# A change to a kernel

A Trainium2 kernel in raw Bass. Each change is traced through the code before it is run; then its result is given, and at the end why.

## The inputs

The reference program's inputs, by name, type and shape:

~~~text
x: float32 [6250, 128]
src: int32 [200000]
dst: int32 [200000]
L0_gnn_kernel: float32 [256, 128]
L0_gnn_bias: float32 [128]
L1_gnn_Wq: float32 [128, 128]
L1_gnn_bq: float32 [128]
L1_gnn_Wk: float32 [128, 128]
L1_gnn_bk: float32 [128]
L1_gnn_Wv: float32 [128, 128]
L1_gnn_bv: float32 [128]
L1_gnn_gamma: float32 [128]
L1_gnn_beta: float32 [128]
~~~

## The kernel

This version passes the check below. Parts that the changes do not touch are left out, as marked.

~~~python
from contextlib import ExitStack
import numpy as np
import concourse.bass as bass
from concourse import mybir
P = 128
FP32 = mybir.dt.float32
BF16 = mybir.dt.bfloat16
FP16 = mybir.dt.float16
I32 = mybir.dt.int32
ALU = mybir.AluOpType
ACT = mybir.ActivationFunctionType
AX = mybir.AxisListType
N_NODES = 6250
N_EDGES = 200000
# ... lines 15 to 18 left out
BINS = -(-N_NODES // P)
# ... lines 20 to 25 left out
T = 122
CHUNKS = -(-COLS // T)
BLK = 8
JS = 16
RB = 4
RANK_GROUPS = -(-BINS // RB)
PB = 6
OB = 42
ROWLEN = RB * T
BIG = 32768
# ... lines 36 to 42 stand in the diff
INC = G * groups0(0) + 2
# ... lines 44 to 48 left out
W0 = D + 1
# ... lines 50 to 63 stand in the diff
NODE_STEPS = -(-BINS // NT)
class Count:
    def __init__(self, sem):
        self.sem, self.n = sem, 0
    def inc(self, ins, by=1):
        ins.then_inc(self.sem, by)
        self.n += by
        return self.n
def build(nc, x, src, dst, k0, b0, wq, bq, wk, bk, wv, bv, gamma, beta, out):
    def sb(name, shape, dt):
        return nc.sbuf_tensor(name, shape, dt).__enter__()
    def sbp(phase, name, shape, dt):
        return phase.enter_context(nc.sbuf_tensor(name, shape, dt))
    def sem(name):
        return nc.semaphore(name).__enter__()
# ... lines 79 to 85 stand in the diff
    kv_d = dram("kv_table", [NODE_SLOTS, 2 * D], FP32)
    bank = [nc.psum_tensor(f"bank{i}", [P, 512], FP32).__enter__() for i in range(8)]
# ... lines 88 to 96 left out
    wT = sb("wT", [P, 3, D], FP32)
# ... lines 98 to 104 stand in the diff
    lb = sbp(sorting, "lb", [P, CHUNKS, BINS + 1], FP32)
    ones_b = sbp(sorting, "ones_b", [P, P], FP16)
    earlier = sbp(sorting, "earlier", [P, P], FP16)
    rank_w = sbp(sorting, "rank_w", [P, P], FP16)
# ... lines 109 to 127 stand in the diff
        src_i = sbp(phase, "src_i", [P, COLS], I32)
        dst_e = sbp(phase, "dst_e", [P, COLS], I32)
# ... lines 130 to 135 left out
        with nc.Block() as block:
            c_pool = Count(sem("s_const"))
            @block.sync
            def _(sp):
                sp.wait_ge(s_pad, 2)
                with nc.allow_non_contiguous_dma("the last edges, one to a partition"):
                    for a, t in ((src, src_i), (dst, dst_e)):
                        sp.dma_start(t[:, 0:FULL], a[0:FULL * P].rearrange("(p c) -> p c", c=FULL))\
                          .then_inc(s_edge, 16)
                        sp.dma_start(t[0:TAIL, FULL:FULL + 1],
                                     a[FULL * P:N_EDGES].rearrange("(p c) -> p c", c=1)).then_inc(s_edge, 16)
                sp.wait_ge(s_xpad, 1)
                head = (BINS - 1) * P
                sp.dma_start(xs0[:, 0:BINS - 1, :],
                             x[0:head, :].rearrange("(n p) f -> p n f", p=P)).then_inc(s_x, 16)
                sp.dma_start(xs0[0:LAST_NODES, BINS - 1, :], x[head:N_NODES, :]).then_inc(s_x, 16)
            @block.scalar
            def _(a):
                for i, w in enumerate((wq, wk, wv)):
                    a.dma_start(wn[:, i, :], w).then_inc(s_wl, 16)
                a.dma_start(k0_s[:, :, :], k0.rearrange("(t p) f -> p t f", p=P)).then_inc(s_wl, 16)
                a.wait_ge(s_wl, 16 * 4)
            @block.gpsimd
            def _(g):
# ... lines 160 to 167 left out
                c_pool.inc(g.affine_select(out=earlier[:, :], in_=earlier[:, :], compare_op=ALU.is_gt, fill=0.0,
                                           base=0, pattern=[[1, P]], channel_multiplier=-1))
                g.memset(zeros, 0.0).then_inc(s_zset, 1)
# ... lines 171 to 177 stand in the diff
            def _(v):
# ... lines 179 to 201 left out
    with ExitStack() as phase:
# ... lines 203 to 211 stand in the diff
        rows = sbp(phase, "rows", [2 * RANK_GROUPS, 2, RB, T], FP16)
        posg = table("posg", [RANK_GROUPS, T], FP32)
# ... lines 214 to 228 left out
        te_i = table("te_i", [BINS - 1], I32)
        te = table("te", [BINS - 1], FP32)
        cmp = table("cmp", [2, BINS - 1], FP32)
        cuts = table("cuts", [2], FP32)
# ... lines 233 to 240 stand in the diff
        slot_row = sbp(phase, "slot_row", [1, 2, INC], I32)
        bin0_row = sbp(phase, "bin0_row", [1, 2, INC], I32)
        away = table("away", [2, G, P], BF16)
        oh0 = table("oh0", [OHR, G, P], BF16)
        hn = table("hn", [2, 2, D], FP32)
# ... lines 246 to 269 stand in the diff
        s_wTr = sem("s_wTr")
# ... lines 271 to 287 left out
        s_lb = sem("s_lb")
        s_lbr = sem("s_lbr")
# ... lines 290 to 293 left out
        s_rank = sem("s_rank")
# ... lines 295 to 301 left out
        s_vTs = sem("s_vTs")
        s_inc = sem("s_inc")
# ... lines 304 to 308 left out
        s_m0 = sem("s_m0")
# ... lines 310 to 316 stand in the diff
        share = lambda i, n: bins_of[i * RANK_GROUPS // n:(i + 1) * RANK_GROUPS // n] if i < n else []
# ... lines 318 to 329 left out
        stage_at = lambda n, j: 1 + 3 * n // 2 + 2 * j
# ... lines 331 to 336 left out
        with nc.Block() as block:
            @block.sync
            def _(sp):
                sp.wait_ge(s_zset, 1)
# ... lines 341 to 350 stand in the diff
                        sp.wait_ge(s_row[k % 2], 16 * (k // 2))
                    sp.dma_start(base_d[k % 2, :, 0:BINS, 0:m].rearrange("l b t -> b l t"), hl[:, k % 2, :, 0:m])\
                      .then_inc(s_bw[k % 2], 16)
                    sp.wait_ge(s_bw[k % 2], 16 * (k // 2 + 1))
                    if k >= 2:
                        sp.wait_ge(s_rank, RANK_GROUPS * (k - 1))
# ... lines 357 to 362 stand in the diff
                sp.wait_ge(s_bw2, 16)
            @block.gpsimd
            def _(g):
# ... lines 366 to 377 left out
                c.inc(g.affine_select(out=sel[:, :, :], in_=sel[:, :, :], compare_op=ALU.not_equal,
                                      fill=1.0, base=-RANK_GROUPS, pattern=[[-1, RANK_GROUPS], [0, P]],
                                      channel_multiplier=1))
                c.inc(g.affine_select(out=rank_w[:, :], in_=earlier[:, :], compare_op=ALU.not_equal,
# ... lines 382 to 388 stand in the diff
                hk_view = hk_d.rearrange("(n p) f -> p n f", p=P)
# ... lines 390 to 395 left out
                for k in range(CHUNKS):
                    g.wait_ge(s_dst, k + 1)
                    for m, (a, b) in enumerate(lots_of(k)):
                        if tile0[k] + b - 1 >= RING0:
                            g.wait_ge(s_m0, last_use(*where(tile0[k] + b - 1 - RING0)) + 1)
                        for t in range(a, b):
# ... lines 402 to 415 stand in the diff
                iota_p = bank[3][:, 0:P]
                def one_hot(o, io, numbers):
# ... lines 418 to 420 left out
                def bins_one_hot(k, parts=range(3)):
                    lots = pieces(tiles_of(k), OB)
                    if k >= 2 and parts[0] == 0:
                        v.wait_ge(s_rank, RANK_GROUPS * (k - 1))
# ... lines 425 to 435 left out
                                ins.then_inc(s_oh, 1)
# ... lines 437 to 457 stand in the diff
                                          op0=ALU.arith_shift_right))
                    c.inc(v.tensor_scalar(out=hl_i[:, 1, 0:m], in0=base_i[:, 0:m], scalar1=P - 1, scalar2=None,
# ... lines 460 to 464 left out
                def ranks(k, lot):
                    m = tiles_of(k)
                    for b0, b1 in lot:
                        r = RANK_GROUPS * k + b0 // RB
                        v.wait_ge(s_rank, r + 1)
# ... lines 470 to 502 left out
                def values(q):
# ... lines 504 to 511 left out
                    v.tensor_tensor(
                        out=val[:, q % 2, :, :, 0:b - a],
                        in0=pw[:, :, :, a:b].rearrange("p l w t -> p (l w) t").unsqueeze(2).to_broadcast(shape),
                        in1=oh_j[:, :, a:b].unsqueeze(1).to_broadcast(shape), op=ALU.mult).then_inc(s_val, 1)
                def slots(k):
                    v.wait_ge(s_low, k + 1)
                    after(v, c)
                    v.scalar_tensor_tensor(out=vv[:, :], in0=bank[4][:, P:2 * P], scalar=1024.0, in1=low[:, :],
                                           op0=ALU.mult, op1=ALU.add).then_inc(s_v, 1)
# ... lines 521 to 523 left out
                    v.tensor_scalar(out=dst0[:, k % 2, :], in0=v_i[:, :], scalar1=8191, scalar2=None,
# ... lines 525 to 551 stand in the diff
                    c.inc(v.tensor_scalar(out=lohi[:, :], in0=cuts[:, :], scalar1=tcol[:, 0:1], scalar2=None,
# ... lines 553 to 556 left out
                    after(v, c)
# ... lines 558 to 564 stand in the diff
                    after(v, c)
                    c.inc(v.tensor_scalar(out=vt_i[:, :], in0=vt_i[:, :], scalar1=13, scalar2=None,
                                          op0=ALU.arith_shift_right))
                    after(v, c)
                    v.tensor_copy(rT[:, :], vt_i[:, :]).then_inc(s_inc, 1)
                def cut_rows(k):
# ... lines 571 to 580 stand in the diff
                regs = {}
                def add(k, g):
# ... lines 583 to 597 left out
                def split_rest(u):
# ... lines 599 to 602 left out
                    v.scalar_tensor_tensor(out=rest[:, u % 4, 0:m, :], in0=acc[:, 2 * u:2 * u + m, 0:D], scalar=0.5,
                                           in1=hk3[:, 2 * u % (2 * LOT):2 * u % (2 * LOT) + m, 0:D],
                                           op0=ALU.mult, op1=ALU.subtract).then_inc(s_rest, 1)
                def split_low(u):
# ... lines 607 to 609 left out
                    v.tensor_tensor(out=hk3[:, s, 2 * D:3 * D], in0=rest[:, u % 4, 0:m, :], in1=hk3[:, s, D:2 * D],
                                    op=ALU.subtract).then_inc(s_lo, 1)
                def pair(u):
                    if 0 <= u - 3 < PAIRS:
# ... lines 614 to 678 stand in the diff
                        c.inc(v.bn_stats(out=stats[:, n, :], in_=xs0[:, n, :]))
# ... lines 680 to 685 left out
                def scale():
# ... lines 687 to 689 left out
                    v.scalar_tensor_tensor(out=nbias[:, :], in0=mv[:, :, 0], scalar=-1.0, in1=rstd[:, :],
                                           op0=ALU.mult, op1=ALU.mult).then_inc(s_ln0, 1)
# ... lines 692 to 705 left out
                for i in range(step0[1]):
                    if i + 1 < step0[1]:
                        values(i + 1)
# ... lines 709 to 714 stand in the diff
# ... lines 715 to 722 left out
                for k in range(1, CHUNKS + 1):
                    n = len(pieces(tiles_of(k), PB)) if k < CHUNKS else 0
                    for g in range(turn_groups(k)):
                        if g < groups0(k - 1):
                            add(k - 1, g)
                        for i in step_at(g, n):
# ... lines 729 to 737 left out
                            if i == 8 and k + 2 < CHUNKS:
# ... lines 739 to 744 stand in the diff
# ... lines 745 to 747 left out
                        if n and g == stage_at(n, 3):
# ... lines 749 to 756 stand in the diff
                    m = tiles_of(k)
# ... lines 758 to 764 left out
                def prefix(k):
                    m = tiles_of(k)
                    t.wait_ge(s_cntb, k + 1)
                    t.matmul(bank[2][0:BINS, 0:m + 1], cnt_b[0:m, :], earlier[0:m, 0:m + 1], start=True, stop=True)\
# ... lines 769 to 778 stand in the diff
                        r = RANK_GROUPS * k + b0 // RB
# ... lines 780 to 785 left out
                        t.matmul(o, sel[:, b0 // RB, :], rows[:, k % 2, 0:b1 - b0, 0:m],
                                 start=False, stop=True).then_inc(s_rank, 1)
# ... lines 788 to 803 left out
                def cut(k):
                    t.wait_ge(s_inc, k + 1)
# ... lines 806 to 812 stand in the diff
# ... lines 813 to 864 left out
                for i in range(step0[1]):
# ... lines 866 to 871 stand in the diff
# ... lines 872 to 876 left out
                for k in range(1, CHUNKS + 1):
                    n = len(pieces(tiles_of(k), PB)) if k < CHUNKS else 0
                    for g in range(turn_groups(k)):
                        if g < groups0(k - 1):
                            sums(k - 1, g)
                        for i in step_at(g, n):
# ... lines 883 to 887 left out
                            if i == 6 and k + 2 < CHUNKS:
# ... lines 889 to 894 stand in the diff
                            cut(k)
            @block.scalar
            def _(a):
# ... lines 898 to 906 left out
# ... lines 907 to 913 stand in the diff
# ... lines 914 to 999 left out
    with ExitStack() as phase:
# ... lines 1001 to 1024 left out
        s_left = sem("s_left")
# ... lines 1026 to 1041 stand in the diff
                def update(k):
# ... lines 1043 to 1188 left out
            def _(sp):
                sp.wait_ge(s_xpad2, 1)
                head = (BINS - 1) * P
                sp.dma_start(xs[:, 0:BINS - 1, :],
                             x[0:head, :].rearrange("(n p) f -> p n f", p=P)).then_inc(s_x2, 16)
                sp.dma_start(xs[0:LAST_NODES, BINS - 1, :], x[head:N_NODES, :]).then_inc(s_x2, 16)
                sp.dma_start(bin_row[:, :], bin_d.rearrange("(a n) -> a n", a=1)).then_inc(s_bin, 16)
                kv_view = kv_d.rearrange("(n p) f -> p n f", p=P)
                for k in range(NODE_STEPS):
                    sp.wait_ge(s_qkv, k * NT + nt(k))
                    if k:
                        sp.wait_ge(s_left, k)
                    sp.dma_start(kv_view[:, cut(k), :], qkv[:, k % 4, 0:nt(k), D:3 * D])\
                      .then_inc(s_kvw[k % 4], 16)
                sp.wait_ge(s_bin, 16)
                for i in range(4):
                    sp.wait_ge(s_kvw[i], 16 * len(range(i, NODE_STEPS, 4)))
    by_head = lambda t: t.rearrange("p n (h d) -> p n h d", d=HEAD_DIM)
    with ExitStack() as phase:
        nat = vT
# ... lines 1209 to 1215 left out
        ohT = sbp(phase, "ohT", [P, 2, G * P], BF16)
# ... lines 1217 to 1224 stand in the diff
        s_i1 = sem("s_i1")
# ... lines 1226 to 1235 left out
        s_s = sem("s_s")
# ... lines 1237 to 1247 stand in the diff
                    r = u % RING1
                    g.wait_ge(s_di, min((u * G + G - 1) // (4 * P), len(quads) - 1) + 1)
                    if u >= RING1:
                        g.wait_ge(s_wgh, u - RING1 + 1)
                    for i in range(G):
                        t = u * G + i
                        g.indirect_dma_start(out=kv[:, r, i, :], out_offset=None, in_=kv_d,
                                             in_offset=bass.IndirectOffsetOnAxis(dst_i[:, t:t + 1], 0))\
                         .then_inc(s_gk[r], 16)
# ... lines 1257 to 1378 left out
            def _(t):
# ... lines 1380 to 1404 left out
                def sums(u):
# ... lines 1406 to 1409 left out
                    for i in range(G):
                        ins = t.matmul(bank[4 + u % 2][:, i * W:(i + 1) * W], oh_f[:, u % 4, i, :],
# ... lines 1412 to 1418 stand in the diff
                t.wait_ge(s_r1, len(quads))
# ... lines 1420 to 1441 left out
            def _(a):
                def root(k):
                    a.wait_ge(s_var2, k + 1)
                    a.activation(rstd[:, cut(k)], rstd[:, cut(k)], ACT.Sqrt).then_inc(s_root2, 1)
                def normal(k):
                    a.wait_ge(s_ln2, k + 1)
                    for n in range(k * NT, k * NT + nt(k)):
                        ins = a.activation(o1[:, n, :], o1[:, n, :], ACT.Identity, scale=rstd[:, n:n + 1],
                                           bias=nbias[:, n:n + 1])
                    ins.then_inc(s_z, 1)
                for k in range(NODE_STEPS + 1):
                    if k < NODE_STEPS:
                        root(k)
                    if k:
                        normal(k - 1)
# ... lines 1457 to 1499 left out
            def _(sp):
                body = out[0:(BINS - 1) * P, :].rearrange("(n p) f -> p n f", p=P)
                for k in range(NODE_STEPS):
                    sp.wait_ge(s_fin, k + 1)
                    if k < NODE_STEPS - 1:
                        sp.dma_start(body[:, cut(k), :], o1[:, cut(k), :]).then_inc(s_out, 16)
                sp.dma_start(out[(BINS - 1) * P:N_NODES, :], o1[0:LAST_NODES, BINS - 1, :]).then_inc(s_out, 16)
                sp.wait_ge(s_out, 16 * NODE_STEPS)
# ... lines 1508 to 1522 left out
~~~

## The check

Each version is built for the chip and then run in the instruction-level simulator with its race detector on. The run must end, and the outputs must be finite and agree with the reference within bounds. A version can fail by a data race, a semaphore race, a deadlock, NaN or inf, wrong values, a read of memory that it has not written, or a refusal by the build. The simulator fills memory that was never written with NaN and refuses most reads of bytes that still belong to an earlier tile.

## Change 1, to the kernel above

~~~diff
--- before.py
+++ after.py
@@ -36,7 +36,7 @@
 tiles_of = lambda k: min(T, COLS - k * T)
 pieces = lambda n, m: [(a, min(a + m, n)) for a in range(0, n, m)]
 G = 3
-slot_tiles = lambda k: -(-((tiles_of(k) * P + BINS * (BLK - 1)) // BLK) // JS)
+slot_tiles = lambda k: -(-(min((k + 1) * T * P, N_EDGES) - k * T * P) // P)
 cuts0 = lambda k: slot_tiles(k) + BINS - 1
 groups0 = lambda k: -(-cuts0(k) // G)
 members = lambda k, g: min(G, cuts0(k) - g * G)
@@ -50,14 +50,16 @@
 PAIRS = -(-BINS // 2)
 LOT = 8
 LOTS = -(-BINS // LOT)
-TILES = (N_EDGES + CHUNKS * BINS * (BLK - 1) + BINS * (P - 1)) // P
+TILES = (N_EDGES + BINS * (P - 1)) // P
+RUN = T * P
+CAPT = -(-(N_EDGES + RUN + P) // P)
+LOCAL = P * P + RUN
+RUN_LOT = 12
 GROUPS = -(-TILES // G)
 TT = 13
 SLOT_TILES = TT * P
-DUMP = SLOT_TILES * JS
-CHUNK_BLOCKS = P * JS
 assert GROUPS * G <= SLOT_TILES and slot_tiles(0) + 1 <= P
-EARLY = 2
+assert SLOT_TILES - N_EDGES // P <= P
 REGS = 24
 RING1 = 8
 NT = 4
@@ -79,7 +81,8 @@
     def after(v, c, n=None):
         v.wait_ge(c.sem, c.n if n is None else n)
     dram = lambda name, shape, dt: nc.dram_tensor(name, shape, dt, kind="Internal").ap()
-    sorted_d = dram("sorted_blocks", [DUMP + CHUNKS * CHUNK_BLOCKS, BLK], FP32)
+    local_d = dram("sorted_chunk", [2, LOCAL], FP32)
+    bins_d = dram("slots_by_bin", [(BINS * CAPT + P) * P], FP32)
     base_d = dram("tile_bases", [2, 2, RANK_GROUPS * RB, T], FP16)
     bin_d = dram("bin_of_tile", [SLOT_TILES], I32)
     hk_d = dram("hk_table", [NODE_SLOTS, ROW], BF16)
@@ -98,7 +101,7 @@
     acc = sb("acc", [P, BINS, W], FP32)
     placed = ExitStack()
     vT = sbp(placed, "vT", [P, CHUNKS, P], FP32)
-    dest = sbp(placed, "dest", [P, CHUNKS, JS], I32)
+    nat_row = sbp(placed, "nat_row", [P, TT], I32)
     sorting = ExitStack()
     bin_b = sbp(sorting, "bin_b", [P, COLS], FP16)
     pcs = sbp(sorting, "pcs", [P, 2, COLS], FP16)
@@ -109,19 +112,20 @@
     sel = sbp(sorting, "sel", [2 * RANK_GROUPS, RANK_GROUPS, P], FP16)
     iota_b = sbp(sorting, "iota_b", [P, BINS, OB], FP16)
     iota_l = sbp(sorting, "iota_l", [P, P], FP16)
-    block_id = sbp(sorting, "block_id", [P, JS], FP32)
     tcol = sbp(sorting, "tcol", [P, 1], FP32)
+    tcol_less = sbp(sorting, "tcol_less", [P, 1], FP32)
     tcol_b = sbp(sorting, "tcol_b", [P, 1], BF16)
     iota_i = sbp(sorting, "iota_i", [P, INC], FP32)
     iota_256 = sbp(sorting, "iota_256", [P, INC], FP32)
-    dump_at = sbp(sorting, "dump_at", [P, CHUNKS], FP32)
+    bin_at = sbp(sorting, "bin_at", [P, BINS], FP32)
     tile_id = sbp(sorting, "tile_id", [P, TT], FP32)
     got = sbp(sorting, "got", [P, RING0, ROW], BF16)
     xs0 = got[:, :, :].rearrange("p a b -> p (a b)")[:, 0:2 * BINS * D].bitcast(FP32)\
         .rearrange("p (n f) -> p n f", f=D)
     s_zero = sem("s_zero")
     s_x = sem("s_x")
-    s_sc = [sem(f"s_sc{i}") for i in range(2)]
+    quads = pieces(TT, 4)
+    s_nat = [sem(f"s_nat{i}") for i in range(len(quads))]
     zeros = vT[:, :, :].rearrange("p a b -> p (a b)")
     zero_h = zeros[0:2 * RANK_GROUPS, 0:ROWLEN // 2].bitcast(FP16)
     with ExitStack() as phase:
@@ -171,7 +175,7 @@
                 c_pool.inc(g.memset(acc[:, :, D:W0], 1.0))
                 iota(iota_l[:, :], pattern=[[1, P]], base=0, channel_multiplier=0)
                 iota(iota1[:, :], pattern=[[1, P]], base=1, channel_multiplier=0)
-                iota(block_id[:, :], pattern=[[1, JS]], base=0, channel_multiplier=JS)
+                iota(tcol_less[:, :], pattern=[[1, 1]], base=-1, channel_multiplier=1)
                 iota(tcol[:, :], pattern=[[1, 1]], base=0, channel_multiplier=1)
                 after(g, c_pool)
             @block.vector
@@ -203,9 +207,15 @@
         table = lambda name, shape, dt: sbp(phase, name, [P] + shape, dt)
         oh = table("oh", [2, BINS, T], FP16)
         cnt_b = table("cnt_b", [BINS], FP16)
-        nbc_i = sbp(phase, "nbc_i", [BINS, 1], I32)
-        nbc = sbp(phase, "nbc", [BINS, 1], FP16)
-        lbs = sbp(phase, "lbs", [BINS, 1], FP32)
+        n_of = sbp(phase, "n_of", [BINS, 1], I32)
+        nbc_i = sbp(phase, "nbc_i", [BINS, 2], I32)
+        nbc = sbp(phase, "nbc", [BINS, 2], FP16)
+        lbs = sbp(phase, "lbs", [BINS, CHUNKS], FP32)
+        lbs_i = sbp(phase, "lbs_i", [BINS, 1], I32)
+        lb2_i = sbp(phase, "lb2_i", [BINS, 2], I32)
+        lb2 = sbp(phase, "lb2", [BINS, 2], FP32)
+        at_tile = sbp(phase, "at_tile", [BINS, 2, P], FP16)
+        from_slot = sbp(phase, "from_slot", [BINS, P], FP16)
         base_i = sbp(phase, "base_i", [BINS, T], I32)
         hl_i = sbp(phase, "hl_i", [BINS, 2, T], I32)
         hl = sbp(phase, "hl", [BINS, 2, 2, T], FP16)
@@ -233,8 +243,6 @@
         lohi = table("lohi", [2], FP32)
         since = table("since", [INC], FP32)
         pick = table("pick", [INC], BF16)
-        reach = table("reach", [JS, BINS + 1], FP32)
-        binb = table("binb", [JS], FP32)
         binT = table("binT", [BLK, JS], BF16)
         negx = table("negx", [2, INC], FP32)
         slot_f = sbp(phase, "slot_f", [1, INC], I32)
@@ -246,24 +254,20 @@
         hT = table("hT", [2, 2, P], FP32)
         rest = table("rest", [4, 2, D], FP32)
         hk3 = table("hk3", [2 * LOT, ROW], BF16)
-        spare = oh[:, :, :, :].rearrange("p a b t -> p (a b t)").bitcast(FP32)
-        def late(i, n, m):
-            a = i * CHUNKS * (BINS + 1)
-            return spare[:, a:a + n * m].rearrange("p (n m) -> p n m", m=m)
-        nb = late(0, CHUNKS, BINS)
-        nbT = late(1, BINS, CHUNKS)
-        mask2 = late(2, BINS, CHUNKS)
-        incl2 = late(3, BINS, CHUNKS)
-        delta = late(4, CHUNKS, BINS + 1)
-        dd = late(5, CHUNKS, BINS + 1)
+        reach = oh[:, :, :, :].rearrange("p a b t -> p (a b t)").bitcast(FP32)[:, 0:TT * BINS]\
+            .rearrange("p (n m) -> p n m", m=BINS)
+        cum = table("cum", [BINS], FP32)
+        nb = table("nb", [BINS], FP32)
+        run_row = sbp(phase, "run_row", [1, 2, 2, BINS], I32)
+        end_row = sbp(phase, "end_row", [1, BINS], I32)
         tl_i = table("tl_i", [BINS], I32)
         tl = table("tl", [BINS], FP32)
         tend = table("tend", [BINS], FP32)
-        tb = table("tb", [BINS], FP32)
-        tb16 = table("tb16", [BINS], FP32)
+        step_b = table("step_b", [BINS], FP32)
+        ones_t = table("ones_t", [BINS], FP32)
         bt_f = table("bt_f", [TT], FP32)
         bt_i = table("bt_i", [TT], I32)
-        moved = table("moved", [JS], FP32)
+        moved = table("moved", [TT], FP32)
         s_more = sem("s_more")
         s_num = sem("s_num")
         s_wT = sem("s_wT")
@@ -310,7 +314,14 @@
         s_a0 = sem("s_a0")
         s_btab = sem("s_btab")
         s_bw2 = sem("s_bw2")
-        s_dest = sem("s_dest")
+        s_bof = sem("s_bof")
+        s_bins = sem("s_bins")
+        s_runs = sem("s_runs")
+        s_loc = [sem(f"s_loc{i}") for i in range(2)]
+        s_cp = [sem(f"s_cp{i}") for i in range(2)]
+        s_ends = sem("s_ends")
+        s_end = sem("s_end")
+        s_nrow = sem("s_nrow")
         steps = [(k, a, b) for k in range(CHUNKS) for a, b in pieces(tiles_of(k), PB)]
         step0 = [sum(len(pieces(tiles_of(i), PB)) for i in range(k)) for k in range(CHUNKS + 1)]
         bins_of = pieces(BINS, RB)
@@ -341,10 +352,13 @@
                 for i in range(2):
                     sp.dma_start(base_d[i, :, :, :].rearrange("l (g b) t -> (l g) (b t)", b=RB), zero_h)\
                       .then_inc(s_zero, 16)
-                sp.dma_start(sorted_d[0:DUMP, :].rearrange("(p c) w -> p (c w)", p=P), zeros)\
-                  .then_inc(s_zero, 16)
-                sp.wait_ge(s_zero, 48)
-                for k in range(CHUNKS):
+                for i in range(2):
+                    sp.dma_start(local_d[i, P * P:LOCAL].rearrange("(p c) -> p c", c=P), zeros[0:T, 0:P])\
+                      .then_inc(s_zero, 16)
+                slots_at = bins_d.rearrange("(r c) -> r c", c=P)
+                sp.dma_start(slots_at[BINS * CAPT:BINS * CAPT + P, :], zeros[:, 0:P]).then_inc(s_zero, 16)
+                sp.wait_ge(s_zero, 16 * 5)
+                def base_rows(k):
                     m = tiles_of(k)
                     sp.wait_ge(s_base, k + 1)
                     if k >= 2:
@@ -357,6 +371,40 @@
                     sp.dma_start(rows[:, k % 2, :, :].rearrange("q b t -> q (b t)"),
                                  base_d[k % 2, :, :, :].rearrange("l (g b) t -> (l g) (b t)", b=RB))\
                       .then_inc(s_row[k % 2], 16)
+                def numbers(row, top):
+                    _, regs = nc.values_load_multi_w_load_instructions(
+                        row, engines=[mybir.EngineType.SP], min_val=0, max_val=top,
+                        skip_runtime_bounds_check_because="counts of at most N_EDGES edges, beside a bin's start")
+                    return regs
+                def append_runs(k):
+                    sp.wait_ge(s_vTs, k + 1)
+                    if k >= 2:
+                        sp.wait_ge(s_cp[k % 2], 16 * BINS * (k // 2))
+                    sp.dma_start(local_d[k % 2, 0:P * P].rearrange("(p c) -> p c", c=P), vT[:, k, :])\
+                      .then_inc(s_loc[k % 2], 16)
+                    sp.wait_ge(s_loc[k % 2], 16 * (k // 2 + 1))
+                    sp.wait_ge(s_runs, k + 1)
+                    if k:
+                        sp.wait_ge(s_cp[(k - 1) % 2], 16 * BINS * ((k - 1) // 2 + 1))
+                    for a, b in pieces(BINS, RUN_LOT):
+                        begin = numbers(run_row[0:1, k % 2, 0, a:b], RUN)
+                        to = numbers(run_row[0:1, k % 2, 1, a:b], (BINS - 1) * CAPT * P + N_EDGES)
+                        for i in range(b - a):
+                            sp.dma_start(bins_d[bass.ds(to[i], RUN)], local_d[k % 2, bass.ds(begin[i], RUN)])\
+                              .then_inc(s_cp[k % 2], 16)
+                base_rows(0)
+                base_rows(1)
+                for k in range(CHUNKS):
+                    if k + 2 < CHUNKS:
+                        base_rows(k + 2)
+                    append_runs(k)
+                sp.wait_ge(s_ends, 1)
+                sp.wait_ge(s_cp[(CHUNKS - 1) % 2], 16 * BINS * ((CHUNKS - 1) // 2 + 1))
+                for a, b in pieces(BINS, 2 * RUN_LOT):
+                    to = numbers(end_row[0:1, a:b], (BINS - 1) * CAPT * P + N_EDGES)
+                    for i in range(b - a):
+                        sp.dma_start(bins_d[bass.ds(to[i], P)], bins_d[BINS * CAPT * P:BINS * CAPT * P + P])\
+                          .then_inc(s_end, 16)
                 sp.wait_ge(s_btab, 1)
                 with nc.allow_non_contiguous_dma("one tile's bin to a partition"):
                     sp.dma_start(bin_d.rearrange("(c p) -> p c", p=P), bt_i[:, :]).then_inc(s_bw2, 16)
@@ -382,7 +430,7 @@
                                       fill=float(BIG), base=0, pattern=[[-1, P]], channel_multiplier=1))
                 c.inc(g.tensor_copy(identb[:, :], ident[:, :]))
                 c.inc(g.tensor_copy(tcol_b[:, :], tcol[:, :]))
-                iota(dump_at[:, :], pattern=[[CHUNK_BLOCKS, CHUNKS]], base=DUMP, channel_multiplier=0)
+                iota(bin_at[:, :], pattern=[[CAPT, BINS]], base=0, channel_multiplier=0)
                 iota(tile_id[:, :], pattern=[[P, TT]], base=0, channel_multiplier=1)
                 after(g, c)
                 g.sem_inc(s_more, 1)
@@ -402,14 +450,15 @@
                             g.indirect_dma_start(out=got[:, (tile0[k] + t) % RING0, :], out_offset=None, in_=hk_d,
                                                  in_offset=bass.IndirectOffsetOnAxis(dst0[:, k % 2, t:t + 1], 0))\
                              .then_inc(s_g[(lot0[k] + m) % GSEMS], 16)
-                g.wait_ge(s_zero, 48)
-                for k in range(EARLY):
-                    g.wait_ge(s_dest, k + 1)
-                    for j in range(JS):
-                        g.indirect_dma_start(out=sorted_d,
-                                             out_offset=bass.IndirectOffsetOnAxis(dest[:, k, j:j + 1], 0),
-                                             in_=vT[:, k, j * BLK:(j + 1) * BLK], in_offset=None)\
-                         .then_inc(s_sc[k % 2], 16)
+                g.wait_ge(s_zero, 16 * 5)
+                g.wait_ge(s_nrow, 1)
+                g.wait_ge(s_end, 16 * BINS)
+                g.wait_ge(s_inc, CHUNKS)
+                for i, (a, b) in enumerate(quads):
+                    for j in range(a, b):
+                        g.indirect_dma_start(out=vT[:, j, :], out_offset=None, in_=bins_d.rearrange("(r c) -> r c", c=P),
+                                             in_offset=bass.IndirectOffsetOnAxis(nat_row[:, j:j + 1], 0))\
+                         .then_inc(s_nat[i], 16)
             @block.vector
             def _(v):
                 c = Count(sem("s_v2"))
@@ -437,21 +486,21 @@
                 def block_counts(k):
                     m = tiles_of(k)
                     v.wait_ge(s_pre, k + 1)
-                    c.inc(v.tensor_scalar(out=nbc_i[:, :], in0=bank[2][0:BINS, m:m + 1], scalar1=float(BLK - 1),
-                                          scalar2=None, op0=ALU.add))
-                    after(v, c)
-                    c.inc(v.tensor_scalar(out=nbc_i[:, :], in0=nbc_i[:, :], scalar1=3, scalar2=None,
-                                          op0=ALU.arith_shift_right))
+                    c.inc(v.tensor_copy(n_of[:, :], bank[2][0:BINS, m:m + 1]))
+                    after(v, c)
+                    c.inc(v.tensor_scalar(out=nbc_i[:, 0:1], in0=n_of[:, :], scalar1=P - 1, scalar2=None,
+                                          op0=ALU.bitwise_and))
+                    c.inc(v.tensor_scalar(out=nbc_i[:, 1:2], in0=n_of[:, :], scalar1=P * P - P, scalar2=None,
+                                          op0=ALU.bitwise_and))
                     after(v, c)
                     v.tensor_copy(nbc[:, :], nbc_i[:, :]).then_inc(s_nb, 1)
                 def bases(k):
                     m = tiles_of(k)
                     v.wait_ge(s_lb, k + 1)
                     c.inc(v.tensor_copy(lb[:, k, :], bank[2][:, P:P + BINS + 1]))
-                    v.tensor_scalar(out=lbs[:, :], in0=bank[2][0:BINS, 192:193], scalar1=float(BLK), scalar2=None,
-                                    op0=ALU.mult).then_inc(s_lbr, 1)
+                    v.tensor_copy(lbs[:, k:k + 1], bank[2][0:BINS, 192:193]).then_inc(s_lbr, 1)
                     v.wait_ge(s_lbr, k + 1)
-                    v.tensor_scalar(out=base_i[:, 0:m], in0=bank[2][0:BINS, 0:m], scalar1=lbs[:, 0:1],
+                    v.tensor_scalar(out=base_i[:, 0:m], in0=bank[2][0:BINS, 0:m], scalar1=lbs[:, k:k + 1],
                                     scalar2=None, op0=ALU.add).then_inc(s_pread, 1)
                     v.wait_ge(s_pread, k + 1)
                     c.inc(v.tensor_scalar(out=hl_i[:, 0, 0:m], in0=base_i[:, 0:m], scalar1=7, scalar2=None,
@@ -525,27 +574,34 @@
                                     op0=ALU.bitwise_and).then_inc(s_dst, 1)
                 def incidences(k):
                     after(v, c)
-                    c.inc(v.tensor_scalar(out=te_i[:, :], in0=lb[:, k, 1:BINS], scalar1=float(JS - 1), scalar2=None,
+                    c.inc(v.tensor_scalar(out=te_i[:, :], in0=lb[:, k, 1:BINS], scalar1=float(P - 1), scalar2=None,
                                           op0=ALU.add))
-                    shape = [P, JS, BINS - 1]
-                    c.inc(v.tensor_tensor(out=reach[:, :, 0:BINS - 1],
-                                          in0=block_id[:, :].unsqueeze(2).to_broadcast(shape),
-                                          in1=lb[:, k, 1:BINS].unsqueeze(1).to_broadcast(shape), op=ALU.is_ge))
-                    after(v, c)
-                    c.inc(v.tensor_scalar(out=te_i[:, :], in0=te_i[:, :], scalar1=4, scalar2=None,
+                    c.inc(v.tensor_copy(lbs_i[:, :], lbs[:, k:k + 1]))
+                    after(v, c)
+                    c.inc(v.tensor_scalar(out=te_i[:, :], in0=te_i[:, :], scalar1=7, scalar2=None,
                                           op0=ALU.arith_shift_right))
-                    c.inc(v.tensor_reduce(out=binb[:, :], in_=reach[:, :, 0:BINS - 1], axis=AX.X, op=ALU.add))
+                    c.inc(v.tensor_scalar(out=lb2_i[:, 0:1], in0=lbs_i[:, :], scalar1=7, scalar2=None,
+                                          op0=ALU.arith_shift_right))
+                    c.inc(v.tensor_scalar(out=lb2_i[:, 1:2], in0=lbs_i[:, :], scalar1=P - 1, scalar2=None,
+                                          op0=ALU.bitwise_and))
                     after(v, c)
                     c.inc(v.tensor_scalar(out=te[:, :], in0=te_i[:, :], scalar1=-1.0, scalar2=0.0,
                                           op0=ALU.add, op1=ALU.max))
-                    c.inc(v.tensor_scalar(out=binb[:, :], in0=binb[:, :], scalar1=tcol[:, 0:1], scalar2=256.0,
-                                          op0=ALU.add, op1=ALU.mult))
-                    after(v, c)
+                    c.inc(v.tensor_copy(lb2[:, :], lb2_i[:, :]))
+                    after(v, c)
+                    if k:
+                        v.wait_ge(s_bins, k)
+                    c.inc(v.tensor_scalar(out=at_tile[:, 0, :], in0=iota_l[0:BINS, :], scalar1=lb2[:, 0:1], scalar2=None,
+                                          op0=ALU.is_equal))
+                    c.inc(v.tensor_scalar(out=at_tile[:, 1, :], in0=iota_l[0:BINS, :], scalar1=lb2[:, 0:1], scalar2=None,
+                                          op0=ALU.is_gt))
+                    v.tensor_scalar(out=from_slot[:, :].rearrange("p (w j) -> p w j", j=JS),
+                                    in0=iota_l[0:BINS, :].rearrange("p (j w) -> p w j", w=BLK), scalar1=lb2[:, 1:2],
+                                    scalar2=None, op0=ALU.is_ge).then_inc(s_bof, 1)
                     c.inc(v.tensor_scalar(out=cmp[:, 0, :], in0=te[:, :], scalar1=tcol[:, 0:1], scalar2=None,
                                           op0=ALU.is_lt))
                     c.inc(v.tensor_scalar(out=cmp[:, 1, :], in0=te[:, :], scalar1=tcol[:, 0:1], scalar2=None,
                                           op0=ALU.is_le))
-                    c.inc(v.tensor_copy(binT[:, :, :], binb[:, :].unsqueeze(1).to_broadcast([P, BLK, JS])))
                     after(v, c)
                     c.inc(v.tensor_reduce(out=cuts[:, :], in_=cmp[:, :, :], axis=AX.X, op=ALU.add))
                     after(v, c)
@@ -558,7 +614,25 @@
                     c.inc(v.scalar_tensor_tensor(out=pick[:, :], in0=iota_i[:, :], scalar=lohi[:, 1:2],
                                                  in1=since[:, :], op0=ALU.is_le, op1=ALU.mult))
                     after(v, c)
+                def runs(k):
+                    c.inc(v.tensor_tensor(out=nb[:, :], in0=lb[:, k, 1:BINS + 1], in1=lb[:, k, 0:BINS],
+                                          op=ALU.subtract))
+                    if k >= 2:
+                        v.wait_ge(s_cp[k % 2], 16 * BINS * (k // 2))
+                    c.inc(v.tensor_copy(run_row[:, k % 2, 0, :], lb[0:1, k, 0:BINS]))
+                    if k == 0:
+                        c.inc(v.memset(cum[:, :], 0.0))
+                        c.inc(v.tensor_scalar(out=bin_at[:, :], in0=bin_at[:, :], scalar1=float(P), scalar2=None,
+                                              op0=ALU.mult))
+                    after(v, c)
+                    v.tensor_tensor(out=run_row[:, k % 2, 1, :], in0=cum[0:1, :], in1=bin_at[0:1, :], op=ALU.add)\
+                     .then_inc(s_runs, 1)
+                    v.wait_ge(s_runs, k + 1)
+                    c.inc(v.tensor_tensor(out=cum[:, :], in0=cum[:, :], in1=nb[:, :], op=ALU.add))
                 def rows_of_slots(k):
+                    v.wait_ge(s_bins, k + 1)
+                    c.inc(v.tensor_scalar(out=binT[:, :, :].rearrange("p w j -> p (w j)"), in0=bank[2][:, 384:384 + P],
+                                          scalar1=tcol_less[:, 0:1], scalar2=256.0, op0=ALU.add, op1=ALU.mult))
                     v.wait_ge(s_vTs, k + 1)
                     c.inc(v.tensor_copy(vt_i[:, :].rearrange("p (w j) -> p w j", j=JS),
                                         vT[:, k, :].rearrange("p (j w) -> p w j", w=BLK)))
@@ -571,10 +645,10 @@
                     v.wait_ge(s_x0, k + 1)
                     c.inc(v.tensor_tensor(out=negx[:, k % 2, :], in0=iota_256[:, :], in1=bank[2][:, 0:INC],
                                           op=ALU.subtract))
-                    c.inc(v.tensor_scalar(out=slot_f[:, :], in0=bank[2][0:1, 256:256 + INC],
+                    c.inc(v.tensor_scalar(out=slot_f[:, :], in0=bank[2][0:1, 192:192 + INC],
                                           scalar1=float(tile0[k] % RING0), scalar2=None, op0=ALU.add))
                     c.inc(v.tensor_tensor(out=bin0_row[:, k % 2, :], in0=iota_i[0:1, :],
-                                          in1=bank[2][0:1, 256:256 + INC], op=ALU.subtract))
+                                          in1=bank[2][0:1, 192:192 + INC], op=ALU.subtract))
                     after(v, c)
                     v.tensor_scalar(out=slot_row[:, k % 2, :], in0=slot_f[:, :], scalar1=RING0 - 1, scalar2=None,
                                     op0=ALU.bitwise_and).then_inc(s_rows, 1)
@@ -614,65 +688,39 @@
                         split_rest(u - 3)
                     if 0 <= u - 5 < PAIRS:
                         split_low(u - 5)
-                def destinations(k):
-                    shape = [P, JS, BINS + 1]
-                    c.inc(v.tensor_tensor(out=reach[:, :, :], in0=block_id[:, :].unsqueeze(2).to_broadcast(shape),
-                                          in1=lb[:, k, :].unsqueeze(1).to_broadcast(shape), op=ALU.is_ge))
-                    after(v, c)
+                def bin_tables():
+                    v.wait_ge(s_rank, RANK_GROUPS * CHUNKS)
+                    after(v, c)
+                    v.tensor_tensor(out=end_row[:, :], in0=cum[0:1, :], in1=bin_at[0:1, :], op=ALU.add)\
+                     .then_inc(s_ends, 1)
+                    c.inc(v.tensor_scalar(out=tl_i[:, :], in0=cum[:, :], scalar1=float(P - 1), scalar2=None,
+                                          op0=ALU.add))
+                    c.inc(v.memset(ones_t[:, :], 1.0))
+                    after(v, c)
+                    c.inc(v.tensor_scalar(out=tl_i[:, :], in0=tl_i[:, :], scalar1=7, scalar2=None,
+                                          op0=ALU.arith_shift_right))
+                    after(v, c)
+                    c.inc(v.tensor_copy(tl[:, :], tl_i[:, :]))
+                    after(v, c)
+                    c.inc(v.tensor_tensor_scan(out=tend[:, :], data0=ones_t[:, :], data1=tl[:, :], initial=0.0,
+                                               op0=ALU.mult, op1=ALU.add))
+                    c.inc(v.tensor_scalar(out=step_b[:, :], in0=tl[:, :], scalar1=-1.0, scalar2=float(CAPT),
+                                          op0=ALU.mult, op1=ALU.add))
+                    after(v, c)
+                    shape = [P, TT, BINS]
+                    c.inc(v.tensor_tensor(out=reach[:, :, :], in0=tile_id[:, :].unsqueeze(2).to_broadcast(shape),
+                                          in1=tend[:, :].unsqueeze(1).to_broadcast(shape), op=ALU.is_ge))
+                    after(v, c)
+                    c.inc(v.tensor_reduce(out=bt_f[:, :], in_=reach[:, :, 0:BINS - 1], axis=AX.X, op=ALU.add))
+                    after(v, c)
+                    v.tensor_copy(bt_i[:, :], bt_f[:, :]).then_inc(s_btab, 1)
                     c.inc(v.tensor_tensor(out=reach[:, :, :], in0=reach[:, :, :],
-                                          in1=dd[:, k, :].unsqueeze(1).to_broadcast(shape), op=ALU.mult))
+                                          in1=step_b[:, :].unsqueeze(1).to_broadcast(shape), op=ALU.mult))
                     after(v, c)
                     c.inc(v.tensor_reduce(out=moved[:, :], in_=reach[:, :, :], axis=AX.X, op=ALU.add))
                     after(v, c)
-                    v.tensor_tensor(out=dest[:, k, :], in0=moved[:, :], in1=block_id[:, :], op=ALU.add)\
-                     .then_inc(s_dest, 1)
-                def bin_tables():
-                    flat = lambda t: t[:, :, :].rearrange("p a b -> p (a b)")
-                    v.wait_ge(s_rank, RANK_GROUPS * CHUNKS)
-                    c.inc(v.memset(mask2[:, :, :], 1.0))
-                    after(v, c)
-                    c.inc(v.memset(mask2[:, :, 0:1], 0.0))
-                    c.inc(v.tensor_tensor(out=nb[:, :, :], in0=lb[:, :, 1:BINS + 1], in1=lb[:, :, 0:BINS],
-                                          op=ALU.subtract))
-                    after(v, c)
-                    c.inc(v.tensor_copy(nbT[:, :, :], nb[:, :, :].rearrange("p s b -> p b s")))
-                    after(v, c)
-                    c.inc(v.tensor_tensor_scan(out=flat(incl2), data0=flat(mask2), data1=flat(nbT), initial=0.0,
-                                               op0=ALU.mult, op1=ALU.add))
-                    after(v, c)
-                    c.inc(v.tensor_scalar(out=tl_i[:, :], in0=incl2[:, :, CHUNKS - 1], scalar1=float(JS - 1),
-                                          scalar2=None, op0=ALU.add))
-                    c.inc(v.tensor_tensor(out=delta[:, :, 0:BINS],
-                                          in0=incl2[:, :, :].rearrange("p b s -> p s b"),
-                                          in1=lb[:, :, 1:BINS + 1], op=ALU.subtract))
-                    c.inc(v.tensor_copy(delta[:, :, BINS:BINS + 1], dump_at[:, :].unsqueeze(2)))
-                    after(v, c)
-                    c.inc(v.tensor_scalar(out=tl_i[:, :], in0=tl_i[:, :], scalar1=4, scalar2=None,
-                                          op0=ALU.arith_shift_right))
-                    after(v, c)
-                    c.inc(v.tensor_copy(tl[:, :], tl_i[:, :]))
-                    after(v, c)
-                    c.inc(v.tensor_tensor_scan(out=tend[:, :], data0=mask2[:, :, 1], data1=tl[:, :], initial=0.0,
-                                               op0=ALU.mult, op1=ALU.add))
-                    after(v, c)
-                    c.inc(v.tensor_tensor(out=tb[:, :], in0=tend[:, :], in1=tl[:, :], op=ALU.subtract))
-                    after(v, c)
-                    c.inc(v.tensor_scalar(out=tb16[:, :], in0=tb[:, :], scalar1=float(JS), scalar2=None,
-                                          op0=ALU.mult))
-                    shape = [P, TT, BINS - 1]
-                    c.inc(v.tensor_tensor(out=reach[:, 0:TT, 0:BINS - 1],
-                                          in0=tile_id[:, :].unsqueeze(2).to_broadcast(shape),
-                                          in1=tb[:, 1:BINS].unsqueeze(1).to_broadcast(shape), op=ALU.is_ge))
-                    after(v, c)
-                    c.inc(v.tensor_reduce(out=bt_f[:, :], in_=reach[:, 0:TT, 0:BINS - 1], axis=AX.X, op=ALU.add))
-                    c.inc(v.tensor_tensor(out=delta[:, :, 0:BINS], in0=delta[:, :, 0:BINS],
-                                          in1=tb16[:, :].unsqueeze(1).to_broadcast([P, CHUNKS, BINS]), op=ALU.add))
-                    after(v, c)
-                    v.tensor_copy(bt_i[:, :], bt_f[:, :]).then_inc(s_btab, 1)
-                    c.inc(v.tensor_copy(dd[:, :, 0:1], delta[:, :, 0:1]))
-                    c.inc(v.tensor_tensor(out=dd[:, :, 1:BINS + 1], in0=delta[:, :, 1:BINS + 1],
-                                          in1=delta[:, :, 0:BINS], op=ALU.subtract))
-                    after(v, c)
+                    v.tensor_tensor(out=nat_row[:, :], in0=moved[:, :], in1=tile_id[:, :], op=ALU.add)\
+                     .then_inc(s_nrow, 1)
                 def normalise():
                     v.wait_ge(s_x, 32)
                     for n in range(BINS):
@@ -709,6 +757,7 @@
                     pair(NEXT + i)
                 slots(0)
                 incidences(0)
+                runs(0)
                 bins_one_hot(1)
                 rows_of_slots(0)
                 cut_rows(0)
@@ -739,6 +788,8 @@
                                 bases(k + 2)
                             if i == 10:
                                 incidences(k)
+                            if i == 12:
+                                runs(k)
                             if k + 1 < CHUNKS:
                                 ranks(k + 1, share(i, n - 1))
                         if n and g == stage_at(n, 0):
@@ -749,8 +800,6 @@
                             cut_rows(k)
                         if k == CHUNKS - 1 and g == stage_at(n, 4):
                             bin_tables()
-                        if k == CHUNKS - 1 and 0 < g - stage_at(n, 4) <= CHUNKS:
-                            destinations(g - stage_at(n, 4) - 1)
             @block.tensor
             def _(t):
                 def counts(k):
@@ -769,10 +818,19 @@
                      .then_inc(s_pre, 1)
                 def block_bounds(k):
                     t.wait_ge(s_nb, k + 1)
-                    t.matmul(bank[2][:, P:P + BINS + 1], nbc[:, 0:1].to_broadcast([BINS, P]), earlier[0:BINS, 0:BINS + 1],
-                             start=True, stop=True)
-                    t.matmul(bank[2][0:BINS, 192:193], earlier[0:BINS, 0:BINS], nbc[:, :], start=True, stop=True)\
-                     .then_inc(s_lb, 1)
+                    for i in range(2):
+                        t.matmul(bank[2][:, P:P + BINS + 1], nbc[:, i:i + 1].to_broadcast([BINS, P]),
+                                 earlier[0:BINS, 0:BINS + 1], start=(i == 0), stop=(i == 1))
+                    for i in range(2):
+                        ins = t.matmul(bank[2][0:BINS, 192:193], earlier[0:BINS, 0:BINS], nbc[:, i:i + 1],
+                                       start=(i == 0), stop=(i == 1))
+                    ins.then_inc(s_lb, 1)
+                def bins_of_slots(k):
+                    t.wait_ge(s_bof, k + 1)
+                    t.wait_ge(s_inc, k)
+                    t.matmul(bank[2][:, 384:384 + P], at_tile[:, 0, :], from_slot[:, :], start=True, stop=False)
+                    t.matmul(bank[2][:, 384:384 + P], at_tile[:, 1, :], ones_b[0:BINS, :], start=False, stop=True)\
+                     .then_inc(s_bins, 1)
                 def rank(k, lot):
                     m = tiles_of(k)
                     for b0, b1 in lot:
@@ -806,7 +864,7 @@
                     t.matmul(bank[2][:, 0:INC], binT[:, :, :].rearrange("p w j -> p (w j)"), pick[:, :],
                              start=True, stop=False)
                     t.matmul(bank[2][:, 0:INC], rT[:, :], pick[:, :], start=False, stop=True)
-                    t.matmul(bank[2][0:1, 256:256 + INC], tcol_b[:, :], pick[:, :], start=True, stop=True)\
+                    t.matmul(bank[2][0:1, 192:192 + INC], tcol_b[:, :], pick[:, :], start=True, stop=True)\
                      .then_inc(s_x0, 1)
                 regs = {}
                 def sums(k, g):
@@ -866,6 +924,7 @@
                     place(i)
                     pair(NEXT + i)
                 turn(0)
+                bins_of_slots(0)
                 cut(0)
                 counts(1)
                 prefix(1)
@@ -889,6 +948,8 @@
                                 block_bounds(k + 2)
                             if k + 1 < CHUNKS:
                                 rank(k + 1, share(i, n - 1))
+                        if n and g == stage_at(n, 0):
+                            bins_of_slots(k)
                         if n and g == stage_at(n, 1):
                             turn(k)
                         if n and g == stage_at(n, 2):
@@ -907,7 +968,7 @@
                 def keep(k):
                     a.wait_ge(s_vt, k + 1)
                     if k == 0:
-                        a.wait_ge(s_zero, 48)
+                        a.wait_ge(s_zero, 16 * 5)
                     a.activation(vT[:, k, :].rearrange("p (j w) -> p w j", w=BLK),
                                  bank[2][:, 256:256 + P].rearrange("p (w j) -> p w j", j=JS), ACT.Copy).then_inc(s_vTs, 1)
                 def hot(k, g):
@@ -1026,16 +1087,6 @@
         s_qmid = sem("s_qmid")
         s_kvw = [sem(f"s_kvw{i}") for i in range(4)]
         with nc.Block() as block:
-            @block.gpsimd
-            def _(g):
-                for k in range(EARLY, CHUNKS):
-                    for j in range(JS):
-                        g.indirect_dma_start(out=sorted_d,
-                                             out_offset=bass.IndirectOffsetOnAxis(dest[:, k, j:j + 1], 0),
-                                             in_=vT[:, k, j * BLK:(j + 1) * BLK], in_offset=None)\
-                         .then_inc(s_sc[k % 2], 16)
-                for i in range(2):
-                    g.wait_ge(s_sc[i], 16 * JS * len(range(i, CHUNKS, 2)))
             @block.vector
             def _(v):
                 c = Count(sem("s_v4"))
@@ -1217,8 +1268,6 @@
         prod = sbp(phase, "prod", [P, 2, G, D], FP32)
         att = sbp(phase, "att", [P, 2, G, HEADS], FP32)
         wv_s = sbp(phase, "wv_s", [P, 2, G, W], FP32)
-        quads = pieces(TT, 4)
-        s_nat = [sem(f"s_nat{i}") for i in range(len(quads))]
         s_natT = sem("s_natT")
         s_di = sem("s_di")
         s_r1 = sem("s_r1")
@@ -1237,11 +1286,6 @@
         s_a1 = sem("s_a1")
         weight = bank[6][:, 0:G * HEADS].rearrange("p (g h) -> p g h", h=HEADS)
         with nc.Block() as block:
-            @block.sync
-            def _(sp):
-                view = sorted_d[0:DUMP, :].rearrange("(c p j) w -> p c (j w)", p=P, j=JS)
-                for i, (a, b) in enumerate(quads):
-                    sp.dma_start(nat[:, a:b, :], view[:, a:b, :]).then_inc(s_nat[i], 16)
             @block.gpsimd
             def _(g):
                 for u in range(GROUPS):
@@ -1412,7 +1456,7 @@
                                        wv_s[:, u % 2, i, :], start=True, stop=True)
                     ins.then_inc(s_s, 1)
                 for i, (a, b) in enumerate(quads):
-                    t.wait_ge(s_nat[i], 16)
+                    t.wait_ge(s_nat[i], 16 * (b - a))
                     for j in range(a, b):
                         ins = t.transpose(bank[i][:, (j - a) * P:(j - a + 1) * P], nat[:, j, :], ident[:, :])
                     ins.then_inc(s_natT, 1)
~~~

### Trace

1. The diff, in order.
 - Constants: `slot_tiles` counts edges without padding; `RUN`, `CAPT`, `LOCAL`, `RUN_LOT` are new; `EARLY` and `DUMP` go.
 - DRAM: `sorted_d` becomes `local_d` and `bins_d`.
 - SBUF: `dest` becomes `nat_row`, `block_id` becomes `tcol_less`, `dump_at` becomes `bin_at`; `at_tile`, `from_slot`, `lb2`, `cum`, `nb`, `run_row`, `end_row` and others are added; `reach` aliases `oh`.
 - Semaphores: `s_bof`, `s_bins`, `s_runs`, `s_loc`, `s_cp`, `s_ends`, `s_end`, `s_nrow`; `s_nat` moves earlier; `s_zero` totals change.
 - Sync: zero fills, `base_rows`, `append_runs`, end fills. Gpsimd: row gathers into `vT`.
 - Vector: two-part counts, new `incidences`, `runs`, `rows_of_slots`, `bin_tables`.
 - Tensor: accumulating `block_bounds`, new `bins_of_slots` in `bank[2][:, 384:512]`, `cut`'s row at column 192.
 - The later scatter block and the `nat` load go; the tensor wait on `s_nat` becomes `16 * (b - a)`.

2. Sizes. COLS is 1564, so CHUNKS is 13 and the last chunk has 100 tiles. BINS is 49, RUN 15616, LOCAL 32000. CAPT is ceil(215744/128) = 1686. `slot_tiles(0)` is 122, `cuts0` 170, `groups0` 57, INC 173. `bank[2][:, 0:173]` ends before 192; the row at 192:365 ends before 384. It overlaps the turned tile at 256:384, but `cut(k)` waits `s_inc` k+1, and the vector work behind that waits `s_vTs` k+1, so `keep(k)` has read it.

3. Do runs leave their areas? A read ends at most at 15616+15616 = 31232 < 32000. A destination starts at most N_EDGES into a bin's area; 200000+15616 = 215616 < 1686*128 = 215808. The largest offset is 48*215808+200000 = 10558784, below 2^24, so fp32 holds it exactly. Bins stay disjoint.

4. Are successive chunks' overlapping runs ordered? A run carries data beyond its bin, which the next chunk overwrites. Trip 1 waits `s_cp[0]` at 784, trip 2 waits `s_cp[1]` at 784, trip 12 waits `s_cp[1]` at 4704: each is the full total of the preceding chunk. The end fills wait `s_cp[0]` at 16*49*7. The Trainium skill's DMA page makes the full completion count the order between DMAs, and these waits supply it.

5. Zero fills. Two for `base_d`, two for `local_d`, one for the tail rows: five, matching `16 * 5` on sync, gpsimd and scalar. `zeros[0:T, 0:P]` holds 15616 values, exactly `LOCAL - P*P`. `keep(0)` waits all five before it overwrites the alias `vT`.

6. Can sync and vector deadlock? Sync runs `base_rows(0)`, `base_rows(1)`, then `base_rows(2)`, `append_runs(0)`. `base_rows(k+2)` needs `bases(k+2)` and the ranks of chunk k, both from the turn of chunk k. `runs(k)` waits only for the copies of chunk k-2, which need turn k-2 work. At k = 12 there are 17 steps, so `i == 12` still occurs. No cycle in the printed lines.

7. Who writes `run_row`? `runs(k)` writes part 0, passes `after(v, c)`, then writes part 1 with `s_runs`; sync waits `s_runs` k+1 before loading. Reuse at k+2 waits the copies that used the loaded numbers. `cum` is advanced only after `s_runs` returns.

8. Arithmetic. Counts split as `& 127` and `& 16256`; both parts are exact in FP16. `lb2` gives tile and slot of each bin start. The two matmuls of `bins_of_slots` count starts at or before a slot, bin+1, and `tcol_less` takes one off. (48+127)*256 needs eight significant bits, so BF16 holds it. Operands are [49,128] FP16, legal. The slot order `(w j)` matches `vt_i`.

9. Gathers. For a tile of bin b, `moved` adds CAPT minus the tiles of each earlier bin, so the row is b*CAPT plus the tile in the bin. A tile past all bins falls at BINS*CAPT onward; 1664-1562 = 102 rows at most, inside 128 zero rows. A bin's last tile is filled by P zeros from its end. The gather waits `s_end` 784, `s_nrow`, and `s_inc` 13, so `vT` has no reader left. `reach` aliases `oh` after all `s_rank`.

10. Space and registers. The removed `reach` table alone frees 3200 bytes, more than the new tables add. Lots of 12 pairs load 24 numbers, equal to `REGS`. How sync recycles registers is not printed.

11. PSUM bank 2 with the new region. Is `bins_of_slots` ordered against every other user of the bank? For k >= 1, `s_bof` k+1 comes behind the vector's waited `bases(k+2)` reads and `cut_rows(k-1)`, and `s_inc` k follows `s_vTs` k. That start closes.

12. For k = 0 the tensor code is `turn(0)`, `bins_of_slots(0)`, `cut(0)`. `keep(0)` on scalar reads `bank[2][:, 256:256 + P]` after `s_vt` 1. `bins_of_slots(0)` waits `s_bof` 1 and `s_inc` 0. `s_bof` comes from `incidences(0)`, whose printed lines have no wait on `s_vTs`; the first such wait is in `rows_of_slots(0)`, after `s_bins`. So the tensor write to 384:512 and the scalar read of 256:384 share bank 2 and all quadrants with no printed order.

13. A similar question arises in each later chunk. For k >= 1 `turn(k)` follows `bins_of_slots(k)`, while `rows_of_slots(k)` reads `bank[2][:, 384:384 + P]` after `s_bins` alone, before `s_vTs`. No printed line orders that vector read with the write of `turn(k)` and the read of `keep(k)`; left-out lines may. Previously `binb` came from SBUF, so bank 2 had no vector read at that point. The skill's PSUM page counts any two engines in one bank and quadrant as a collision, disjoint columns and two reads included.

14. Bits: each accumulating pair is issued back to back, so no foreign `start=True` falls inside a group.

15. Weighing. DRAM ordering, counts and values close. The open place is bank 2: bytes are disjoint, so a byte-only detector would let it pass. Judged by bank, the unordered accesses of steps 12 and 13 stand on the printed lines. The forecast is a race by PSUM bank conflict, held with moderate confidence.

Verdict before the run: it fails with a data race (chance of passing: 46 in 100).

### Result

The version failed with a data race.

~~~text
PsumBankConflict: PSUM bank conflict (core 0): PE WRITE(bank2) and the earlier Activation READ(bank2) both use PSUM bank 2, partitions 0-31, and nothing orders them: the earlier instruction is Activation instruction #159 and engine PE is only synchronized with Activation instructions through #158.
Prior Instruction I-95446 : ACT Activation wait:S[s_zero]>=80 out=[dt.float32@vT_set:[[1664, 128], [1, 8], [8, 16]]] in=[dt.float32@bank2_set+256:[[512, 128], [1, 128]], 0, 1, 0] func=ActivationFunctionType.Copy  update:S[s_vTs]++1
Current Instruction I-38190 :  PE Matmult wait:S[s_inc]>=0 out=[dt.float32@bank2_set+384:[[512, 128], [1, 128]]] in=[dt.float16@from_slot_set:[[128, 49], [1, 128]], dt.float16@at_tile_set:[[256, 49], [1, 128]]] start_tensor_calc=True stop_tensor_calc=False tile_size=(64, 128) tile_position=(0, 0) 
~~~

## Trying a fix

Step 12 found this. The PE write to bank2+384 with `wait:S[s_inc]>=0` is `bins_of_slots(0)`; the earlier Activation instruction #159, reading bank2+256 and raising `s_vTs`, is `keep(0)`; PE is synchronized only through #158. The repair orders this write after this read; step 13's early vector read gets its wait earlier too.

~~~diff
--- before.py
+++ after.py
@@ -632,7 +632,7 @@
                 def rows_of_slots(k):
                     v.wait_ge(s_bins, k + 1)
+                    v.wait_ge(s_vTs, k + 1)
                     c.inc(v.tensor_scalar(out=binT[:, :, :].rearrange("p w j -> p (w j)"), in0=bank[2][:, 384:384 + P],
                                           scalar1=tcol_less[:, 0:1], scalar2=256.0, op0=ALU.add, op1=ALU.mult))
-                    v.wait_ge(s_vTs, k + 1)
                     c.inc(v.tensor_copy(vt_i[:, :].rearrange("p (w j) -> p w j", j=JS),
                                         vT[:, k, :].rearrange("p (j w) -> p w j", w=BLK)))
@@ -829,4 +829,5 @@
                     t.wait_ge(s_bof, k + 1)
                     t.wait_ge(s_inc, k)
+                    t.wait_ge(s_vTs, max(k, 1))
                     t.matmul(bank[2][:, 384:384 + P], at_tile[:, 0, :], from_slot[:, :], start=True, stop=False)
                     t.matmul(bank[2][:, 384:384 + P], at_tile[:, 1, :], ones_b[0:BINS, :], start=False, stop=True)\
~~~

`turn(0)` precedes the new tensor wait, and `keep(0)` needs only it and the zero fills on the printed lines, so no cycle appears. For later chunks the count k is already implied by `s_inc`. The vector read now follows `keep(k)`, hence `turn(k)`, and `cut(k)` follows it through `s_inc`. No memory is added. The main risk is a fault hidden behind this one, in the run copies with offsets in registers or in sync's registers. Chance of passing: 74 in 100.

The patched version passed the check.

The run confirms the order between `keep(0)` and `bins_of_slots(0)` and shows no deadlock; the patched version was not run on a chip. The patch cures the fault. It gives up the overlap of that write, and of the `binT` read, with `keep(0)`. The tensor hunk was not tested without the vector hunk, so the need for the vector hunk is not proven by a run.

## Why change 1 failed

The bank decides, not the bytes. The Trainium skill's PSUM page counts two engines in one bank and quadrant as a collision even at disjoint columns. Before the change the next printed PE use of bank 2 after `turn(0)` was `cut(0)`, whose wait for `s_inc` 1 follows the vector's `s_vTs` wait. On a chip an overlap would raise `PSUM_COLLISION` and can spoil the read; chip not run.

The trace in hindsight. The forecast was right, and step 12 decided it. One clause of step 6 is wrong: the ranks of chunk k come before the turn of chunk k, not from it, since `rank(k + 1, share(i, n - 1))` stands in the loop of k; its conclusion is not affected. Step 13's gap, the vector read of columns 384:512 against `turn(k)` and `keep(k)`, was not reported, and the run, stopped at k = 0, does not show whether it was open. Whether it was open rests on left-out lines, those of `turn` among them; step 15 claims it on the printed lines only. In the patched version `rows_of_slots` waits `s_vTs` k+1 first, which closes it either way. Step 15's doubt whether the detector judges by bytes or by bank is settled: columns 256:384 and 384:512 are disjoint and were still refused. Step 10's register recycling on sync stays unprinted, but the patched version was built and passed.

To carry over. When a change puts a new matmul or a new read into free columns of a PSUM bank, check that waits order it before or after every other engine's access to that bank and quadrant, on the first trip especially, where a wait for `k` is a wait for 0.
